# A change to a kernel

A Trainium2 kernel in raw Bass. Each change is traced through the code before it is run; then its result is given, and at the end why.

## The inputs

From the reference program:

~~~python
kernel_name = 'mk_seq_postln_d2_jaxref_r4_d9ccb4'
~~~

The reference program's inputs, by name, type and shape:

~~~text
L0_attn_x: float32 [4, 512, 512]
L0_attn_W_qkv: float32 [512, 3072]
L0_attn_W_out: float32 [2048, 512]
L0_attn_s: float32 [1, 8, 4]
L0_ffn_lut: float32 [16]
L0_ffn_gate_idx: int32 [1376, 512]
L0_ffn_up_idx: int32 [1376, 512]
L0_ffn_down_idx: int32 [512, 1376]
L1_attn_W_Q: float32 [32, 512, 64]
L1_attn_W_K: float32 [8, 512, 64]
L1_attn_W_V: float32 [8, 512, 64]
L1_attn_W_O: float32 [8, 64, 512]
L1_ffn_w_gate_up: float32 [4096, 512]
L1_ffn_w_proj: float32 [512, 2048]
~~~

## The kernel

This version passes the check below. Parts that the changes do not touch are left out, as marked.

~~~python
import itertools
from contextlib import ExitStack
import concourse.bass as bass
from concourse import mybir
ALU = mybir.AluOpType
ACT = mybir.ActivationFunctionType
AX = mybir.AxisListType
F32 = mybir.dt.float32
F32R = mybir.dt.float32r
BF16 = mybir.dt.bfloat16
U16 = mybir.dt.uint16
I32 = mybir.dt.int32
P = 128
B, L, D = 4, 512, 512
KT = D // P
QT = L // P
HD = 64
# ... lines 18 to 25 left out
INTER = 1376
IT = (INTER + P - 1) // P
LUT = 16
TW = 2 * KT * P + D
LUT_COLS = 2 * KT * INTER + IT * D
LUT_CHUNKS = 32
LC = LUT_COLS // LUT_CHUNKS
HID = 4 * D
HT = HID // P
Q_COLS = KT * 2 * HID + HT * D
# ... lines 36 to 40 left out
class Shared:
    def __init__(self, nc):
        self.nc = nc
        self.open = []
    def begin(self):
        self.open.append((ExitStack(), []))
    def semaphore(self, name):
        ctx, used = self.open[-1]
        used.append(ctx.enter_context(self.nc.semaphore(name)))
        return used[-1]
    def clear_old(self, sp):
        for sem in self.open[0][1]:
            sp.sem_clear(sem)
    def drop_old(self):
        self.open.pop(0)[0].close()
def stand(s, engine):
    engine.sem_inc(s.stood, 1)
# ... lines 58 to 77 left out
def first_attention(s, xT_hi, xT_lo):
    nc = s.nc
    with ExitStack() as ctx:
        sb = lambda name, shape, dt=F32: ctx.enter_context(nc.sbuf_tensor(name, shape, dt))
        sem = lambda name: s.semaphore(name)
        raw = sb("b_raw", [P, KT * GW])
        wq = [sb(f"b_wq_{n}", [P, KT, GW], F32R) for n in ("hi", "lo")]
        wo = [sb(f"b_wo_{n}", [P, NPAIR, D], F32R) for n in ("hi", "lo")]
# ... lines 86 to 98 left out
        pT = [sb(f"b_pT_{n}", [P, 2, L], F32R) for n in ("hi", "lo")]
        o32 = sb("b_o32", [P, L])
        o = [sb(f"b_o_{n}", [P, NPAIR, L], F32R) for n in ("hi", "lo")]
# ... lines 102 to 157 left out
        t_ready = sem("b_t_ready")
        t_hi = sem("b_t_hi")
        t_lo = sem("b_t_lo")
# ... lines 161 to 185 left out
        def _(sp):
# ... lines 187 to 190 left out
            def stack_queries(block_index, pair):
                lo, hi = slice(0, HD), slice(HD, P)
# ... lines 193 to 195 left out
            def stack_keys(block_index, par):
                lo, hi = slice(0, HD), slice(HD, P)
# ... lines 198 to 244 left out
            lo, hi = slice(0, HD), slice(HD, P)
# ... lines 246 to 259 left out
        def _(pe):
# ... lines 261 to 361 left out
            def scores(g, b, st, before):
# ... lines 363 to 376 left out
                for bank, t in zip(banks, tiles):
                    lo = max(0, t - 1) * P
# ... lines 379 to 446 left out
        def _(pool):
# ... lines 448 to 490 left out
            def weight_rest(count, part, whi, wlo):
                pool.wait_ge(raw_hi, count)
                nc.gpsimd.tensor_tensor(wlo, part, whi.bitcast(F32), ALU.subtract).then_inc(raw_lo, 1)
# ... lines 494 to 557 left out
        def _(act):
            def rope_evacuate(r, v_read):
# ... lines 560 to 564 left out
                nc.scalar.copy(rope_x[:], s.M[:]).then_inc(rope_in, 1)
# ... lines 566 to 593 left out
            def exponentials(g, b, st, before):
# ... lines 595 to 597 left out
                if c == 0 and (before or h >= 2):
                    act.wait_ge(t_ready, 4 * (GQ * u + h) - 4)
# ... lines 600 to 613 left out
            def weight_split(count, part, whi):
                act.wait_ge(raw_in, 16 * count)
                nc.scalar.copy(whi, part).then_inc(raw_hi, 1)
            def unit(g, b, before, this):
                u = B * g + b
                full, half = slice(0, P), slice(0, HD)
                for st in range(STEPS):
# ... lines 621 to 628 left out
                    if this if st >= 3 else before:
                        j = STEPS * u + st - 3
                        for i in range(2):
                            act.wait_ge(t_ready, 2 * j + 1 + i)
                            nc.scalar.copy(pT[0][:, i, :], s.T[:, i, :]).then_inc(t_hi, 1)
# ... lines 634 to 663 left out
            def turned_high(b, tiles=range(KT)):
                for kt in tiles:
                    n = KT * b + kt
                    act.wait_ge(xt_ready, n + 1)
                    nc.scalar.copy(xT_hi[:, kt, L * b:L * (b + 1)], turn_banks[n % nturn]).then_inc(xt_hi, 1)
# ... lines 669 to 673 left out
            nc.scalar.copy(ident_bf[:], s.ident[:]).then_inc(window_cast, 1)
# ... lines 675 to 693 left out
        def _(dve):
# ... lines 695 to 728 left out
            def normalise(pair):
                dve.wait_ge(rb_m, pair + 1)
                dve.wait_ge(o_add, 2 * pair + 2)
                nc.vector.tensor_tensor(o32[:], o32[:], s.M[:], ALU.mult).then_inc(o_norm, 1)
# ... lines 733 to 740 left out
            def v_split(v_index, par):
# ... lines 742 to 745 left out
                nc.vector.tensor_tensor(v[:, par, :, HD:P], mv, v[:, par, :, 0:HD].bitcast(F32),
                                        ALU.subtract).then_inc(v_done, 1)
            def unit(g, b, before, this):
                u = B * g + b
                full, half = slice(0, P), slice(0, HD)
                for st in range(STEPS):
# ... lines 752 to 755 left out
                    if this if st >= 3 else before:
                        for i in range(2):
                            dve.wait_ge(t_hi, 2 * (STEPS * u + st - 3) + 1 + i)
                            nc.vector.tensor_tensor(pT[1][:, i, :], s.T[:, i, :], pT[0][:, i, :].bitcast(F32),
                                                    ALU.subtract).then_inc(t_lo, 1)
# ... lines 761 to 809 left out
            def turned_low(b, tiles=range(KT)):
                for kt in tiles:
                    n = KT * b + kt
                    cols = slice(L * b, L * (b + 1))
                    dve.wait_ge(xt_hi, n + 1)
                    nc.vector.tensor_tensor(xT_lo[:, kt, cols], turn_banks[n % nturn], xT_hi[:, kt, cols].bitcast(F32),
                                            ALU.subtract).then_inc(xt_lo, 1)
# ... lines 817 to 831 left out
            nc.vector.tensor_tensor(first_l, first_x, first_h.bitcast(F32), ALU.subtract).then_inc(first_lo, 1)
            for b in range(2, B):
                turned_low(b)
            pairs = lut[:].rearrange("p (j two) -> p j two", two=2)
            nc.vector.tensor_tensor(lut_step[:], pairs[:, :, 1], pairs[:, :, 0], ALU.subtract).then_inc(lut_diff, 1)
# ... lines 837 to 839 left out
            for g in range(1, NKV):
                for b in range(B):
# ... lines 842 to 852 stand in the diff
        self.dev = sb("dev", [P, QT])
        self.rstd = sb("rstd", [P, QT])
        self.stats_done = sem("stats_done")
        self.mv_done = sem("mv_done")
        self.var_done = sem("var_done")
# ... lines 858 to 864 stand in the diff
def norm_stats(s, n, x_of, b, dve, half=None):
    nc = s.nc
    tiles = range(QT) if half is None else range(QT // 2 * half, QT // 2 * (half + 1))
    for t in tiles:
        nc.vector.bn_stats(n.stats[:, t, :], x_of(t)).then_inc(n.stats_done, 1)
    for t in tiles:
        dve.wait_ge(n.stats_done, QT * b + t + 1)
        stand(s, dve)
        nc.vector.bn_aggr(n.mv[:, t, :], n.stats[:, t, :]).then_inc(n.mv_done, 1)
    if half != 0:
        dve.wait_ge(n.mv_done, QT * b + QT)
        nc.vector.tensor_scalar(n.var[:], n.mv[:, :, 1], EPS, None, ALU.add).then_inc(n.var_done, 1)
def norm_apply(s, n, x_of, xn, b, dve, half=None):
    nc = s.nc
    if half != 1:
        dve.wait_ge(n.dev_done, b + 1)
        nc.vector.reciprocal(n.rstd[:], n.dev[:]).then_inc(n.rstd_done, 1)
        dve.wait_ge(n.rstd_done, b + 1)
    for t in range(QT) if half is None else range(QT // 2 * half, QT // 2 * (half + 1)):
        nc.vector.tensor_scalar(xn[:, t, :], x_of(t), n.mv[:, t, 0:1], n.rstd[:, t:t + 1],
                                ALU.subtract, ALU.mult).then_inc(n.xn_done, 1)
def norm_vector(s, n, x_of, xn, b, dve):
    norm_stats(s, n, x_of, b, dve)
# ... lines 888 to 905 stand in the diff
def transpose_tensor(s, n, xn, b, pe, tiles=range(KT)):
    nc = s.nc
    pe.wait_ge(n.xn_done, QT * b + QT)
    for kt in tiles:
        if kt >= 2:
            pe.wait_ge(n.t_lo, KT * b + kt - 1)
        for t in range(QT):
            last = nc.tensor.transpose(s.T[:, kt % 2, P * t:P * (t + 1)], xn[:, t, P * kt:P * (kt + 1)], s.ident[:])
        last.then_inc(n.t_ready, 1)
def transpose_scalar(s, n, xT, b, act):
    for kt in range(KT):
        act.wait_ge(n.t_ready, KT * b + kt + 1)
        s.nc.scalar.copy(xT[0][:, kt, :], s.T[:, kt % 2, :]).then_inc(n.t_hi, 1)
def transpose_vector(s, n, xT, b, dve, tiles=range(KT)):
    for kt in tiles:
        dve.wait_ge(n.t_hi, KT * b + kt + 1)
        s.nc.vector.tensor_tensor(xT[1][:, kt, :], s.T[:, kt % 2, :], xT[0][:, kt, :].bitcast(F32),
                                  ALU.subtract).then_inc(n.t_lo, 1)
# ... lines 924 to 929 left out
def pieces_of(b, it):
    n = IT * b + it
    return list(range(PIECES_FROM[n], PIECES_FROM[n + 1])) if 0 <= n < len(PIECES_PER) else []
WQ_PIECES = 8
WQ_COLS = KT * D // WQ_PIECES
def first_ffn(s, whi, wlo, wq_sum):
    nc = s.nc
    w32 = s.w32_d.rearrange("p c n -> p (c n)")
# ... lines 938 to 946 stand in the diff
# ... lines 947 to 952 left out
        w_hi = sem("d_w_hi")
        w_lo = sem("d_w_lo")
# ... lines 955 to 972 left out
# ... lines 973 to 980 stand in the diff
            return slice(TW * it, min(TW * (it + 1), LUT_COLS))
        @block.sync
        def _(sp):
            def load(it):
                sp.dma_start(wlo[:, weights_of(it)].bitcast(F32), w32[:, weights_of(it)]).then_inc(w_in[it % AHEAD], 16)
# ... lines 986 to 1000 left out
            for q in range(Q_PIECES):
                for it in range(IT - AHEAD):
                    if pieces_of(0, it)[0] == q:
                        sp.wait_ge(w_hi, it + 1)
                        load(it + AHEAD)
                if q == pieces_of(1, 0)[0]:
                    sp.dma_start(wq_sum[:], s.w_q_d[0].rearrange("p k n -> p (k n)")).then_inc(wq_in, 16)
# ... lines 1008 to 1017 left out
            for i in range(2):
# ... lines 1019 to 1025 stand in the diff
                    return mm3(nc, out, [(whi[:, c:c + w], wlo[:, c:c + w]) for c in cols],
                               [(xT[0][:, kt, :], xT[1][:, kt, :]) for kt in range(KT)])
                def finish(it):
                    k, c = width(it), TW * it + 2 * KT * width(it)
                    pe.wait_ge(h_lo, IT * b + it + 1)
                    for t in range(QT):
                        tok = slice(P * t, P * (t + 1))
                        last = mm3(nc, s.S[:, t, :], [(h[0][0:k, it % 2, tok], h[1][0:k, it % 2, tok])],
                                   [(whi[0:k, c:c + D], wlo[0:k, c:c + D])], it == 0, it == IT - 1)
                    last.then_inc(down_done, 1)
                def sums(pieces):
                    for q in pieces:
                        if q > 0:
                            pe.wait_ge(q_scaled, q)
                        pe.wait_ge(q_cast, q + 1)
                        nc.tensor.matmul(s.M[:, 0:QP], blocks[:], q_abs[:, q % Q_SLOTS, :],
                                         start=True, stop=True).then_inc(q_sum, 1)
                pe.wait_ge(n.t_lo, KT * b + KT)
                for it in range(IT):
                    w = width(it)
                    pieces = pieces_of(b, it - 1)
                    if b == 0:
                        pe.wait_ge(w_lo, it + 1)
                    project(s.T[0:w, it % 2, :], 0, it).then_inc(gate_ready, 1)
                    sums(pieces[0:1])
                    pe.wait_ge(h_done, IT * b + it)
                    project(s.O[0:w, :], 1, it).then_inc(up_ready, 1)
# ... lines 1053 to 1073 stand in the diff
                cols = weights_of(it)
                pool.wait_ge(w_hi, it + 1)
                nc.gpsimd.tensor_tensor(wlo[:, cols], wlo[:, cols].bitcast(F32), whi[:, cols].bitcast(F32),
                                        ALU.subtract).then_inc(w_lo, 1)
            weight_rest(0)
            weight_rest(1)
            for it in range(2, IT):
                weight_rest(it)
            pool.wait_ge(wq_in, 16)
            for i in range(WQ_PIECES * (GQ - 1)):
# ... lines 1084 to 1087 left out
                nc.gpsimd.tensor_tensor(wq_sum[:, cols], wq_sum[:, cols], wq_part[:], ALU.add).then_inc(wq_added, 1)
        @block.scalar
        def _(act):
            def weight_split(it):
                cols = weights_of(it)
                act.wait_ge(w_in[it % AHEAD], 16 * (it // AHEAD + 1))
# ... lines 1094 to 1100 stand in the diff
                    if IT * b + it > 0:
                        act.wait_ge(h_lo, IT * b + it)
# ... lines 1103 to 1109 stand in the diff
                        if q >= Q_SLOTS:
                            act.wait_ge(q_done, q - Q_SLOTS + 1)
                        nc.scalar.copy(q_w[:, q % Q_SLOTS, :], q_raw[:, q % 4, :])
# ... lines 1113 to 1131 stand in the diff
                                            ALU.mult, ALU.max).then_inc(q_scaled, 1)
                def quantise(q):
# ... lines 1134 to 1143 left out
                    nc.vector.tensor_tensor(t, t, a, ALU.subtract).then_inc(q_step, 1)
# ... lines 1145 to 1149 left out
                for it in range(IT):
# ... lines 1151 to 1155 left out
                    dve.wait_ge(silu_done, IT * b + it + 1)
                    dve.wait_ge(up_ready, IT * b + it + 1)
                    nc.vector.tensor_tensor(silu[0:w, :], silu[0:w, :], s.O[0:w, :], ALU.mult).then_inc(h_done, 1)
                    for q in pieces[1:2]:
                        scale(q)
# ... lines 1161 to 1186 stand in the diff
E_SLOTS = 6
# ... lines 1188 to 1190 left out
def e_projection(n):
# ... lines 1192 to 1194 left out
    g = E_PAIRS * (n // E_STEPS) + j
# ... lines 1196 to 1202 stand in the diff
    at = E_TURNED.get(st)
    return (b + 1, at[1]) if at and at[0] == place else None
def e_out(n):
    b, st = divmod(n, E_STEPS)
# ... lines 1207 to 1210 left out
def second_attention(s, w, pool_of_rows):
    nc = s.nc
# ... lines 1213 to 1220 stand in the diff
        hi = sb("e_hi", [P, L], F32R)
        lo = sb("e_lo", [P, L], F32R)
# ... lines 1223 to 1227 left out
        pT = [sb(f"e_pT_{m}", [P, 2, L], F32R) for m in ("hi", "lo")]
        o = [sb(f"e_o_{m}", [P, E_SLOTS, L], F32R) for m in ("hi", "lo")]
# ... lines 1230 to 1238 left out
        w_hi = sem("e_w_hi")
        w_lo = [sem(f"e_w_lo_{x}") for x in "qkvo"]
# ... lines 1241 to 1258 left out
        t_ready = sem("e_t_ready")
        t_hi = sem("e_t_hi")
        t_lo = sem("e_t_lo")
# ... lines 1262 to 1273 left out
        def _(sp):
# ... lines 1275 to 1284 left out
            sp.wait_ge(w_lo[1], 1)
            sp.dma_start(probs[:, 0], s.w_o_d).then_inc(w_in[2], 16)
            s.clear_old(sp)
            for g in range(B * E_PAIRS):
# ... lines 1289 to 1292 left out
                for head, rows in enumerate((LOW, HIGH)):
                    for to in (LOW, HIGH):
                        dst += [kh[to, g % 2, head, :], kl[to, g % 2, head, :]]
                        srcs += [hi[rows, :], lo[rows, :]]
# ... lines 1297 to 1299 left out
        def _(pe):
            freed = []
            def project(name, g, first, last, bank):
                b, j = divmod(g, E_PAIRS)
# ... lines 1304 to 1310 stand in the diff
                for p in range(first, last):
                    ins = nc.tensor.matmul(bank, *products[p], start=p == 0, stop=p == len(products) - 1)
                if last == len(products):
                    if name == "v":
                        ins.then_inc(vT_ready, 1)
                        freed.append((vT_in, g + 1))
                    else:
# ... lines 1318 to 1330 stand in the diff
                for t in range(QT):
                    last = nc.tensor.transpose(s.M[:, P * t:P * (t + 1)], vT[:, P * t:P * (t + 1)], s.ident[:])
                last.then_inc(v_m, 1)
                freed.append((v_done, g + 1))
            def turn_spread(g):
                pe.wait_ge(*freed.pop())
# ... lines 1337 to 1342 left out
            def project_out(b, t, bank):
                tok = slice(P * t, P * (t + 1))
                if b == 0:
                    pe.wait_ge(w_lo[3], 1)
# ... lines 1347 to 1369 left out
            def transposes(m):
# ... lines 1371 to 1373 left out
                for i in range(2):
                    kt = 2 * c + i
                    if m > 0:
                        pe.wait_ge(t_lo, 2 * m - 1 + i)
# ... lines 1378 to 1380 left out
                    last.then_inc(t_ready, 1)
            def values(m):
# ... lines 1383 to 1388 left out
                for i in range(2):
                    pe.wait_ge(t_lo, 2 * m + 1 + i)
# ... lines 1391 to 1395 left out
            def step(n):
# ... lines 1397 to 1408 left out
                if e_out(n):
                    b, t = e_out(n)
                    pe.wait_ge(*freed.pop())
                    project_out(b, t, s.M[:])
                    freed.append((x_added, QT * b + t + 1))
# ... lines 1414 to 1417 left out
                if e_pair(n, 0, 7) is not None:
# ... lines 1419 to 1432 stand in the diff
                project(name, 0, 0, 12, bank)
            pe.wait_ge(m_in, 1)
            turn_v(0)
            for n in range(E_ALL + 4):
                step(n)
# ... lines 1438 to 1440 left out
        def _(pool):
            def qk_rest(r):
                pool.wait_ge(qk_hi, r + 1)
                nc.gpsimd.tensor_tensor(lo[:], m32, hi[:].bitcast(F32), ALU.subtract).then_inc(qk_lo, 1)
# ... lines 1445 to 1450 left out
            def o_rest(g):
# ... lines 1452 to 1460 stand in the diff
                if e_pair(n, 0, 6) is not None:
# ... lines 1462 to 1468 left out
        def _(act):
            def evacuate(name, g, bank):
# ... lines 1471 to 1482 left out
                if r > 0:
# ... lines 1484 to 1490 stand in the diff
                nc.scalar.activation(nm[:, m % 2, :], mx[:, m % 2, :], ACT.Copy, scale=-SCALE).then_inc(nm_ready, 1)
            def exponentials(m):
                head, c = divmod(m, 2)
                g = head // 2
                if c == 0 and head >= 2:
                    act.wait_ge(t_ready, 4 * head - 4)
                if m % 4 == 0 and g >= 2:
                    act.wait_ge(rden_done, g - 1)
                if c == 0 and head < 2:
                    act.wait_ge(w_lo[2 if head else 3], 1)
# ... lines 1501 to 1520 left out
            def weight_split(i):
# ... lines 1522 to 1530 stand in the diff
                evacuate(name, 0, bank)
            weight_split(3)
            for n in range(E_ALL + 5):
# ... lines 1534 to 1538 left out
                if 0 <= n - 3 < E_ALL:
                    for i in range(2):
                        act.wait_ge(t_ready, 2 * (n - 3) + 1 + i)
                        nc.scalar.copy(pT[0][:, i, :], s.T[:, i, :]).then_inc(t_hi, 1)
                if e_turned(n, "a"):
                    turned_high(*e_turned(n, "a"), s.M[:])
# ... lines 1545 to 1548 left out
                if e_projection(n):
# ... lines 1550 to 1564 stand in the diff
                mv = s.M[:].rearrange("p (t h d) -> p t h d", t=QT, h=2)
# ... lines 1566 to 1570 left out
                nc.vector.tensor_tensor(v[:, g % 2, :, :, HD:P], mv, v[:, g % 2, :, :, 0:HD].bitcast(F32),
                                        ALU.subtract).then_inc(v_done, 1)
# ... lines 1573 to 1590 left out
            def normalise(g):
# ... lines 1592 to 1594 left out
                nc.vector.tensor_tensor(of, of, s.M[:], ALU.mult).then_inc(o_norm, 1)
            def add_output(b, t, bank):
                xt = s.x[:, QT * b + t, :]
# ... lines 1598 to 1620 stand in the diff
            weight_rest(3)
            dve.wait_ge(consts, 5)
            for n in range(E_ALL + 4):
# ... lines 1624 to 1626 left out
                if 0 <= n - 3 < E_ALL:
                    for i in range(2):
                        dve.wait_ge(t_hi, 2 * (n - 3) + 1 + i)
                        nc.vector.tensor_tensor(pT[1][:, i, :], s.T[:, i, :], pT[0][:, i, :].bitcast(F32),
                                                ALU.subtract).then_inc(t_lo, 1)
# ... lines 1632 to 1637 left out
                if e_out(n):
                    add_output(*e_out(n), s.M[:])
                if e_pair(n, 1, -2) is not None:
                    v_split(e_pair(n, 1, -2))
                if e_pair(n, 0, 7) is not None:
                    normalise(e_pair(n, 0, 7))
                if e_turned(n, "c"):
                    turned_low(*e_turned(n, "c"), s.M[:])
                if b + 1 < B:
                    norm(b + 1, st)
            for t in range(QT):
                add_output(B - 1, t, s.S[:, t, :])
TC = 2 * KT * P + D
def last_ffn(s, w):
    nc = s.nc
# ... lines 1653 to 1663 stand in the diff
        square = sb("f_square", [P, L])
# ... lines 1665 to 1688 left out
        block = ctx.enter_context(nc.Block())
        @block.sync
        def _(sp):
            for it in range(HT):
# ... lines 1693 to 1695 left out
                    sp.wait_ge(widened, it - 1)
# ... lines 1697 to 1703 stand in the diff
        @block.tensor
        def _(pe):
            def batch(b, after):
                def project(out, col):
                    for kt in range(KT):
                        lhs = w[:, col + P * kt:col + P * (kt + 1)]
                        nc.tensor.matmul(out, lhs, xT[0][:, kt, :], start=kt == 0, stop=False)
                        last = nc.tensor.matmul(out, lhs, xT[1][:, kt, :], start=False, stop=kt == KT - 1)
                    return last
                def finish(it):
                    pe.wait_ge(h_lo, HT * b + it + 1)
                    rhs = w[:, TC * (it + 1) - D:TC * (it + 1)]
                    for t in range(QT):
                        tok = slice(P * t, P * (t + 1))
                        nc.tensor.matmul(s.S[:, t, :], h[0][:, it % 2, tok], rhs, start=it == 0, stop=False)
# ... lines 1719 to 1725 stand in the diff
                    project(s.T[:, it % 2, :], TC * it).then_inc(gate_ready, 1)
                    pe.wait_ge(h_done, HT * b + it)
                    project(s.O[:], TC * it + KT * P).then_inc(up_ready, 1)
                    if it == 1:
# ... lines 1730 to 1740 stand in the diff
                    last = nc.tensor.matmul(s.M[:, 2 * t:2 * t + 2], squares[:, P * t:P * (t + 1)], ones[:],
# ... lines 1742 to 1755 stand in the diff
                    pool.wait_ge(squares_done, HT * b + it)
                    out = squares if it == 0 else square
                    ins = nc.gpsimd.tensor_tensor(out[:], h32[:, it % 2, :], h32[:, it % 2, :], ALU.mult)
                    ins.then_inc(squared, 1)
                    pool.wait_ge(squared, HT * b + it + 1)
                    if it == 0:
# ... lines 1762 to 1773 stand in the diff
                act.wait_ge(raw_in[it % 2], 16 * (it // 2 + 1))
                nc.scalar.copy(w[:, TC * it:TC * (it + 1)], raw[:, it % 2, :]).then_inc(widened, 1)
            def batch(b, before, after):
                for it in range(HT):
                    if not before and it + 2 < HT:
                        widen(it + 2)
                    act.wait_ge(gate_ready, HT * b + it + 1)
                    nc.scalar.activation(silu[:], s.T[:, it % 2, :], ACT.Silu).then_inc(silu_done, 1)
                    act.wait_ge(h_done, HT * b + it + 1)
# ... lines 1783 to 1801 stand in the diff
        @block.vector
        def _(dve):
            nc.vector.memset(ones[:], 1.0).then_inc(ones_done, 1)
            def batch(b, before, after):
                for it in range(HT):
                    dve.wait_ge(silu_done, HT * b + it + 1)
                    dve.wait_ge(up_ready, HT * b + it + 1)
                    if it >= 2:
                        dve.wait_ge(squares_done, HT * b + it - 1)
                    nc.vector.tensor_tensor(h32[:, it % 2, :], silu[:], s.O[:], ALU.mult).then_inc(h_done, 1)
                    dve.wait_ge(h_hi, HT * b + it + 1)
# ... lines 1813 to 1840 stand in the diff
def build(nc, a, out):
    with ExitStack() as ctx:
# ... lines 1843 to 1847 left out
        s.cos_d, s.sin_d, s.ident_d, s.window_d = a["cos"], a["sin"], a["ident"], a["window"]
# ... lines 1849 to 1851 left out
        s.stood = ctx.enter_context(nc.semaphore("stood"))
        s.S = ctx.enter_context(nc.psum_tensor("S", [P, QT, L], F32))
        s.T = ctx.enter_context(nc.psum_tensor("T", [P, 2, L], F32))
        s.O = ctx.enter_context(nc.psum_tensor("O", [P, L], F32))
        s.M = ctx.enter_context(nc.psum_tensor("M", [P, L], F32))
        s.x = ctx.enter_context(nc.sbuf_tensor("x", [P, B * QT, D], F32))
        s.ident = ctx.enter_context(nc.sbuf_tensor("ident", [P, P], F32))
        with ExitStack() as c:
            xT_hi = c.enter_context(nc.sbuf_tensor("xT_hi", [P, KT, B * L], F32R))
            xT_lo = c.enter_context(nc.sbuf_tensor("xT_lo", [P, KT, B * L], F32R))
# ... lines 1862 to 1881 stand in the diff
    turn = np.concatenate([np.arange(0, 16), np.arange(32, 48), np.arange(16, 32), np.arange(48, 64)])
    heads = i["L0_attn_W_qkv"].reshape(D, (GQ + 2) * NKV, HD)
# ... lines 1884 to 1896 left out
    for it in range(IT):
# ... lines 1898 to 1939 left out
~~~

## The check

Each version is built for the chip and then run in the instruction-level simulator with its race detector on. The run must end, and the outputs must be finite and agree with the reference within bounds. A version can fail by a data race, a semaphore race, a deadlock, NaN or inf, wrong values, a read of memory that it has not written, or a refusal by the build. The simulator fills memory that was never written with NaN and refuses most reads of bytes that still belong to an earlier tile. The race detector takes semaphore waits and drains, with what follows from them, as order. Queue order serves between TensorE's matmuls and transposes, except in the row-tile case below; on another engine it does not order a compute instruction's write after an earlier compute instruction's read, whatever the distance. It also counts as data races, when nothing orders them, two engines on one PSUM bank and 32-partition quadrant, reads included; two matmuls from different row tiles of one tiling mode into one bank and quadrant; and two Pool instructions in which different Q7 cores both read or both write the same 16 partitions, the cores being counted from each operand's start partition. A wait on an engine's compute instruction covers its earlier compute instructions. Most reads of SBUF or PSUM bytes last written under another tensor's name are refused, padding included.

## Change 1, to the kernel above

~~~diff
--- before.py
+++ after.py
@@ -842,11 +842,9 @@
                     unit(g, b, True, True)
             unit(NKV, 0, True, False)
 class Norm:
-    def __init__(self, nc, ctx, name, keeps=True, semaphore=None):
-        self.keeps = keeps
+    def __init__(self, nc, ctx, name):
         sb = lambda n, shape, dt=F32: ctx.enter_context(nc.sbuf_tensor(f"{name}n_{n}", shape, dt))
-        semaphore = semaphore or (lambda n: ctx.enter_context(nc.semaphore(n)))
-        sem = lambda n: semaphore(f"{name}n_{n}")
+        sem = lambda n: ctx.enter_context(nc.semaphore(f"{name}n_{n}"))
         self.stats = sb("stats", [P, QT, 6])
         self.mv = sb("mv", [P, QT, 2])
         self.var = sb("var", [P, QT])
@@ -858,7 +856,6 @@
         self.dev_done = sem("dev_done")
         self.rstd_done = sem("rstd_done")
         self.xn_done = sem("xn_done")
-        self.kept = sem("kept")
         self.t_ready = sem("t_ready")
         self.t_hi = sem("t_hi")
         self.t_lo = sem("t_lo")
@@ -888,18 +885,13 @@
     norm_apply(s, n, x_of, xn, b, dve)
 NORM_IT = 3
 def norm_between(s, n, xn, b, dve, step, x_of=None):
-    x_of = x_of or (lambda t: s.x[:, QT * b + t, :])
+    x_of = x_of or (lambda t: s.x[:, QT * (b % B) + t, :])
     if step in (0, 1):
         norm_stats(s, n, x_of, b, dve, step)
     if step in (3, 4):
-        if step == 3 and n.keeps:
-            dve.wait_ge(n.kept, QT * b)
         norm_apply(s, n, x_of, xn, b, dve, step - 3)
-def norm_keep(s, n, xn, b, pool):
-    for t in range(QT):
-        pool.wait_ge(n.xn_done, QT * b + t + 1)
-        stand(s, pool)
-        s.nc.gpsimd.tensor_copy(s.x[:, QT * b + t, :], xn[:, t, :]).then_inc(n.kept, 1)
+def rows_of(s, b):
+    return s.x[:, QT * (b % B):QT * (b % B + 1), :]
 def norm_scalar(s, n, b, act):
     act.wait_ge(n.var_done, b + 1)
     s.nc.scalar.activation(n.dev[:], n.var[:], ACT.Sqrt).then_inc(n.dev_done, 1)
@@ -938,9 +930,8 @@
     with ExitStack() as ctx:
         sb = lambda name, shape, dt=F32: ctx.enter_context(nc.sbuf_tensor(name, shape, dt))
         sem = lambda name: s.semaphore(name)
-        n = Norm(nc, ctx, "d", keeps=False, semaphore=sem)
+        n, xT = s.norm, s.xT
         wq_part = sb("d_wq_part", [P, WQ_COLS])
-        xT = [sb(f"d_xT_{m}", [P, KT, L], F32R) for m in ("hi", "lo")]
         silu = sb("d_silu", [P, L])
         h = [sb(f"d_h_{m}", [P, 2, L], F32R) for m in ("hi", "lo")]
         q_raw = sb("d_q_raw", [P, 4, QP])
@@ -973,8 +964,6 @@
         wq_part_in = sem("d_wq_part_in")
         wq_added = sem("d_wq_added")
         block = ctx.enter_context(nc.Block())
-        def rows_of(b):
-            return s.x[:, QT * b:QT * (b + 1), :]
         def width(it):
             return min(P, INTER - P * it)
         def weights_of(it):
@@ -1019,7 +1008,7 @@
                 sp.wait_ge(q_out[i], 16 * (Q_PIECES // 2))
         @block.tensor
         def _(pe):
-            def batch(b, after):
+            def batch(b):
                 def project(out, base, it):
                     w = width(it)
                     cols = [TW * it + (base * KT + kt) * w for kt in range(KT)]
@@ -1053,21 +1042,18 @@
                     sums(pieces[1:2])
                     if it == 1:
                         pe.wait_ge(x_added, QT * b)
-                    if after and it == IT - 1:
+                    if it == IT - 1:
                         pe.wait_ge(silu_done, IT * b + IT)
-                        transpose_tensor(s, n, rows_of(b + 1), b + 1, pe, (0, 1))
+                        transpose_tensor(s, n, rows_of(s, b + 1), b + 1, pe, (0, 1))
                     if it >= 1:
                         finish(it - 1)
                     sums(pieces[2:])
-                if after:
-                    transpose_tensor(s, n, rows_of(b + 1), b + 1, pe, (2, 3))
+                transpose_tensor(s, n, rows_of(s, b + 1), b + 1, pe, (2, 3))
                 finish(IT - 1)
             pe.wait_ge(blocks_cast, 1)
-            transpose_tensor(s, n, rows_of(0), 0, pe)
-            batch(0, True)
-            for b in range(1, B - 1):
-                batch(b, True)
-            batch(B - 1, False)
+            transpose_tensor(s, n, rows_of(s, 0), 0, pe)
+            for b in range(B):
+                batch(b)
         @block.gpsimd
         def _(pool):
             def weight_rest(it):
@@ -1094,7 +1080,7 @@
                 nc.scalar.copy(whi[:, cols], wlo[:, cols].bitcast(F32)).then_inc(w_hi, 1)
             act.wait_ge(blocks_in, 16)
             nc.scalar.copy(blocks[:], q_raw[:, 0, 0:P]).then_inc(blocks_cast, 1)
-            def batch(b, after):
+            def batch(b):
                 for it in range(IT):
                     w = width(it)
                     act.wait_ge(gate_ready, IT * b + it + 1)
@@ -1103,7 +1089,7 @@
                     nc.scalar.activation(silu[0:w, :], s.T[0:w, it % 2, :], ACT.Silu).then_inc(silu_done, 1)
                     act.wait_ge(h_done, IT * b + it + 1)
                     nc.scalar.copy(h[0][0:w, it % 2, :], silu[0:w, :]).then_inc(h_hi, 1)
-                    if after and it == IT - 1:
+                    if it == IT - 1:
                         transpose_scalar(s, n, xT, b + 1, act)
                     for q in pieces_of(b, it):
                         act.wait_ge(q_in[q % 4], 16 * (q // 4 + 1))
@@ -1113,19 +1099,17 @@
                         nc.scalar.activation(q_abs[:, q % Q_SLOTS, :], q_raw[:, q % 4, :], ACT.Abs).then_inc(q_cast, 1)
                     if b == 0 and it + 2 < IT:
                         weight_split(it + 2)
-                    if after and it == NORM_IT + 1:
+                    if it == NORM_IT + 1:
                         norm_scalar(s, n, b + 1, act)
             weight_split(0)
             weight_split(1)
             norm_scalar(s, n, 0, act)
             transpose_scalar(s, n, xT, 0, act)
-            batch(0, True)
-            for b in range(1, B - 1):
-                batch(b, True)
-            batch(B - 1, False)
+            for b in range(B):
+                batch(b)
         @block.vector
         def _(dve):
-            def batch(b, after):
+            def batch(b):
                 def scale(q):
                     dve.wait_ge(q_sum, q + 1)
                     nc.vector.tensor_scalar(q_scale[:], s.M[:, 0:QP], 1.0 / GROUP, QUANT_MIN,
@@ -1161,26 +1145,23 @@
                     dve.wait_ge(h_hi, IT * b + it + 1)
                     nc.vector.tensor_tensor(h[1][0:w, it % 2, :], silu[0:w, :], h[0][0:w, it % 2, :].bitcast(F32),
                                             ALU.subtract).then_inc(h_lo, 1)
-                    if after and it == IT - 1:
+                    if it == IT - 1:
                         transpose_vector(s, n, xT, b + 1, dve, (0, 1))
                     for q in pieces[1:2]:
                         quantise(q)
                     for q in pieces[2:]:
                         scale(q)
                         quantise(q)
-                    if after:
-                        norm_between(s, n, rows_of(b + 1), b + 1, dve, it - NORM_IT)
-                if after:
-                    transpose_vector(s, n, xT, b + 1, dve, (2, 3))
+                    norm_between(s, n, rows_of(s, b + 1), b + 1, dve, it - NORM_IT)
+                transpose_vector(s, n, xT, b + 1, dve, (2, 3))
                 dve.wait_ge(down_done, IT * b + IT)
                 for t in range(QT):
                     xt = s.x[:, QT * b + t, :]
                     nc.vector.tensor_tensor(xt, xt, s.S[:, t, :], ALU.add).then_inc(x_added, 1)
-            norm_vector(s, n, lambda t: s.x[:, t, :], rows_of(0), 0, dve)
+            norm_vector(s, n, lambda t: s.x[:, t, :], rows_of(s, 0), 0, dve)
             transpose_vector(s, n, xT, 0, dve)
-            for b in range(B - 1):
-                batch(b, True)
-            batch(B - 1, False)
+            for b in range(B):
+                batch(b)
 E_STEPS = 2 * NKV
 E_ALL = B * E_STEPS
 E_PAIRS = NKV // 2
@@ -1196,7 +1177,7 @@
     return (name, g) if g < B * E_PAIRS else None
 def e_turned(n, place):
     b, st = divmod(n, E_STEPS)
-    if b + 1 >= B:
+    if b >= B:
         return None
     if st == 9 and place == "c":
         return b + 1, 2
@@ -1213,8 +1194,7 @@
     with ExitStack() as ctx:
         sb = lambda name, shape, dt=F32: ctx.enter_context(nc.sbuf_tensor(name, shape, dt))
         sem = lambda name: s.semaphore(name)
-        n_ = Norm(nc, ctx, "e", keeps=False, semaphore=sem)
-        xT = [sb(f"e_xT_{m}", [P, KT, L], F32R) for m in ("hi", "lo")]
+        n_, xT = s.norm, s.xT
         wq_sum = pool_of_rows
         vT, m32 = wq_sum[:, 0:L], wq_sum[:, L:2 * L]
         o32 = wq_sum[:, 2 * L:4 * L].rearrange("p (two n) -> p two n", two=2)
@@ -1304,7 +1284,7 @@
                 i = "qkv".index(name)
                 cols = slice(P * j, P * (j + 1))
                 if first == 0:
-                    pe.wait_ge(n_.t_lo, KT * (b + 1))
+                    pe.wait_ge(n_.t_lo, KT * (B + b + 1))
                     if freed:
                         pe.wait_ge(*freed.pop())
                 products = [(w[a][:, i, kt, cols], xT[x][:, kt, :]) for kt in range(KT) for a, x in ((0, 0), (0, 1), (1, 0))]
@@ -1318,13 +1298,13 @@
                         ins.then_inc(m_ready, 1)
                         freed.append((m_in, 2 * g + "qk".index(name) + 1))
             def turn_x(b, kt):
-                pe.wait_ge(n_.xn_done, QT * (b + 1))
+                pe.wait_ge(n_.xn_done, QT * (B + b + 1))
                 pe.wait_ge(*freed.pop())
                 for t in range(QT):
-                    last = nc.tensor.transpose(s.M[:, P * t:P * (t + 1)], s.x[:, QT * b + t, P * kt:P * (kt + 1)],
+                    last = nc.tensor.transpose(s.M[:, P * t:P * (t + 1)], rows_of(s, b)[:, t, P * kt:P * (kt + 1)],
                                                s.ident[:])
                 last.then_inc(n_.t_ready, 1)
-                freed.append((n_.t_lo, KT * b + kt + 1))
+                freed.append((n_.t_lo, KT * (B + b) + kt + 1))
             def turn_v(g):
                 pe.wait_ge(*freed.pop())
                 pe.wait_ge(vT_in, g + 1)
@@ -1419,14 +1399,6 @@
                     turn_spread(e_pair(n, 0, 7))
                 if e_turned(n, "c"):
                     turn_x(*e_turned(n, "c"))
-            pe.wait_ge(n_.xn_done, QT)
-            for kt in range(KT):
-                if kt >= 2:
-                    pe.wait_ge(n_.t_lo, kt - 1)
-                for t in range(QT):
-                    last = nc.tensor.transpose(s.T[:, kt % 2, P * t:P * (t + 1)], s.x[:, t, P * kt:P * (kt + 1)],
-                                               s.ident[:])
-                last.then_inc(n_.t_ready, 1)
             for name, bank in (("q", s.M[:]), ("k", s.O[:]), ("v", s.S[:, 3, :])):
                 freed.clear()
                 pe.wait_ge(w_lo["qkv".index(name)], 1)
@@ -1452,9 +1424,6 @@
                 pool.wait_ge(o_hi, g + 1)
                 nc.gpsimd.tensor_tensor(o[1][:, g % E_SLOTS, :], o32[:, g % 2, :],
                                         o[0][:, g % E_SLOTS, :].bitcast(F32), ALU.subtract).then_inc(o_lo, 1)
-            pool.wait_ge(w_hi, 1)
-            nc.gpsimd.tensor_tensor(w[1][:, 0].rearrange("p k n -> p (k n)"), wq_sum[:],
-                                    w[0][:, 0].rearrange("p k n -> p (k n)").bitcast(F32), ALU.subtract).then_inc(w_lo[0], 1)
             qk_rest(0)
             qk_rest(1)
             for n in range(E_ALL + 5):
@@ -1484,7 +1453,7 @@
                     act.wait_ge(stacked, 192 * (r // 2) + 64 * (r % 2))
                 nc.scalar.copy(hi[:], m32).then_inc(qk_hi, 1)
             def turned_high(b, kt, bank):
-                act.wait_ge(n_.t_ready, KT * b + kt + 1)
+                act.wait_ge(n_.t_ready, KT * (B + b) + kt + 1)
                 nc.scalar.copy(xT[0][:, kt, :], bank).then_inc(n_.t_hi, 1)
             def negated_maximum(m):
                 act.wait_ge(mx_done, m + 1)
@@ -1522,9 +1491,6 @@
                 act.wait_ge(w_in[i - 1], 16)
                 nc.scalar.copy(w[0][:, i], probs[:, (i - 1) % 2]).then_inc(w_hi, 1)
             nc.scalar.copy(w[0][:, 0].rearrange("p k n -> p (k n)"), wq_sum[:]).then_inc(w_hi, 1)
-            norm_scalar(s, n_, 0, act)
-            for kt in range(KT):
-                turned_high(0, kt, s.T[:, kt % 2, :])
             weight_split(1)
             weight_split(2)
             for name, bank in (("q", s.M[:]), ("k", s.O[:]), ("v", s.S[:, 3, :])):
@@ -1550,15 +1516,15 @@
                     evacuate(*e_projection(n), s.M[:])
                 if e_turned(n, "c"):
                     turned_high(*e_turned(n, "c"), s.M[:])
-                if st == 2 and b + 1 < B:
-                    norm_scalar(s, n_, b + 1, act)
+                if st == 2 and b < B:
+                    norm_scalar(s, n_, B + b + 1, act)
         @block.vector
         def _(dve):
             flat = s.S[:].rearrange("p t n -> p (t n)")
             diagonal = [flat[:, 0:1280].rearrange("p (i n) -> p i n", i=2)[:, :, 0:P],
                         flat[:, 768:2048].rearrange("p (i n) -> p i n", i=2)[:, :, 512:640]]
             def turned_low(b, kt, bank):
-                dve.wait_ge(n_.t_hi, KT * b + kt + 1)
+                dve.wait_ge(n_.t_hi, KT * (B + b) + kt + 1)
                 nc.vector.tensor_tensor(xT[1][:, kt, :], bank, xT[0][:, kt, :].bitcast(F32),
                                         ALU.subtract).then_inc(n_.t_lo, 1)
             def v_split(g):
@@ -1598,23 +1564,23 @@
                 dve.wait_ge(out_m, QT * b + t + 1)
                 nc.vector.tensor_tensor(xt, xt, bank, ALU.add).then_inc(x_added, 1)
             def norm(b, st):
-                x_of = lambda t: s.x[:, QT * b + t, :]
+                x_of = lambda t: rows_of(s, b)[:, t, :]
                 if st in (0, 1):
-                    norm_stats(s, n_, x_of, b, dve, st)
+                    norm_stats(s, n_, x_of, B + b, dve, st)
                 if st in (4, 5):
-                    norm_apply(s, n_, x_of, s.x[:, QT * b:QT * (b + 1), :], b, dve, st - 4)
+                    norm_apply(s, n_, x_of, rows_of(s, b), B + b, dve, st - 4)
             def weight_rest(i):
                 dve.wait_ge(w_hi, i + 1)
                 nc.vector.tensor_tensor(w[1][:, i], probs[:, (i - 1) % 2], w[0][:, i].bitcast(F32),
                                         ALU.subtract).then_inc(w_lo[i], 1)
-            norm_vector(s, n_, lambda t: s.x[:, t, :], s.x[:, 0:QT, :], 0, dve)
+            dve.wait_ge(w_hi, 1)
+            nc.vector.tensor_tensor(w[1][:, 0].rearrange("p k n -> p (k n)"), wq_sum[:],
+                                    w[0][:, 0].rearrange("p k n -> p (k n)").bitcast(F32), ALU.subtract).then_inc(w_lo[0], 1)
             nc.vector.memset(ignore[:], IGNORE).then_inc(consts, 1)
             for t in range(QT - 1):
                 nc.vector.memset(s.S[:, t, P * (t + 1):L], IGNORE).then_inc(consts, 1)
             dve.wait_ge(causal_in, 16)
             nc.vector.tensor_copy(causal[:], spread[:].rearrange("p t h d -> p (t h d)")[:, 0:P].bitcast(I32)).then_inc(consts, 1)
-            for kt in range(KT):
-                turned_low(0, kt, s.T[:, kt % 2, :])
             weight_rest(1)
             weight_rest(2)
             v_split(0)
@@ -1653,11 +1619,9 @@
     with ExitStack() as ctx:
         sb = lambda name, shape, dt=F32: ctx.enter_context(nc.sbuf_tensor(name, shape, dt))
         sem = lambda name: ctx.enter_context(nc.semaphore(name))
-        n = Norm(nc, ctx, "f")
-        n2 = Norm(nc, ctx, "f2", keeps=False)
-        xn = sb("f_xn", [P, QT, D])
+        n, xT = s.norm, s.xT
+        n2 = Norm(nc, ctx, "f2")
         y = sb("f_y", [P, QT, D])
-        xT = [sb(f"f_xT_{m}", [P, KT, L], F32R) for m in ("hi", "lo")]
         silu = sb("f_silu", [P, L])
         h32 = sb("f_h32", [P, 2, L])
         h = [sb(f"f_h_{m}", [P, 2, L], F32R) for m in ("hi", "lo")]
@@ -1697,7 +1661,7 @@
                 per = TC // QP
                 sp.dma_start(raw[:, it % 2, :].rearrange("p (q n) -> p q n", q=per),
                              s.wq_d[per * it:per * (it + 1)].rearrange("q p n -> p q n")).then_inc(raw_in[it % 2], 16)
-            with sp.Fori(0, B) as b:
+            for b in range(B):
                 sp.wait_ge(n2.xn_done, QT * b + QT)
                 sp.dma_start(s.out_d[b].rearrange("(t p) d -> p t d", p=P), y[:]).then_inc(stored, 16)
             sp.wait_ge(stored, 16 * B)
@@ -1719,7 +1683,7 @@
                         last = nc.tensor.matmul(s.S[:, t, :], h[1][:, it % 2, tok], rhs, start=False,
                                                 stop=it == HT - 1)
                     last.then_inc(down_done, 1)
-                pe.wait_ge(n.t_lo, KT * b + KT)
+                pe.wait_ge(n.t_lo, KT * (2 * B + b + 1))
                 for it in range(HT):
                     if isinstance(b, int) and b == 0:
                         pe.wait_ge(widened, it + 1)
@@ -1730,11 +1694,11 @@
                         pe.wait_ge(x_added, QT * b)
                     if after and it == HT - 1:
                         pe.wait_ge(silu_done, HT * b + HT)
-                        transpose_tensor(s, n, xn, b + 1, pe, (0, 1))
+                        transpose_tensor(s, n, rows_of(s, b + 1), 2 * B + b + 1, pe, (0, 1))
                     if it >= 1:
                         finish(it - 1)
                 if after:
-                    transpose_tensor(s, n, xn, b + 1, pe, (2, 3))
+                    transpose_tensor(s, n, rows_of(s, b + 1), 2 * B + b + 1, pe, (2, 3))
                 finish(HT - 1)
                 pe.wait_ge(squares_done, HT * (b + 1))
                 for t in range(QT):
@@ -1742,14 +1706,13 @@
                                             start=True, stop=True)
                 last.then_inc(sums_ready, 1)
             pe.wait_ge(ones_done, 1)
-            transpose_tensor(s, n, xn, 0, pe)
             batch(0, True)
-            with pe.Fori(1, B - 1) as b:
+            for b in range(1, B - 1):
                 batch(b, True)
             batch(B - 1, False)
         @block.gpsimd
         def _(pool):
-            def batch(b, after):
+            def batch(b):
                 pool.wait_ge(sums_ready, b)
                 for it in range(HT):
                     pool.wait_ge(h_done, HT * b + it + 1)
@@ -1762,12 +1725,8 @@
                         pool.sem_inc(squares_done, 1)
                     else:
                         nc.gpsimd.tensor_tensor(squares[:], squares[:], square[:], ALU.add).then_inc(squares_done, 1)
-                    if after and it == NORM_IT + 4:
-                        norm_keep(s, n, xn, b + 1, pool)
-            norm_keep(s, n, xn, 0, pool)
-            with pool.Fori(0, B - 1) as b:
-                batch(b, True)
-            batch(B - 1, False)
+            for b in range(B):
+                batch(b)
         @block.scalar
         def _(act):
             def widen(it):
@@ -1783,19 +1742,17 @@
                     nc.scalar.copy(h[0][:, it % 2, :], h32[:, it % 2, :]).then_inc(h_hi, 1)
                     if it == NORM_IT + 1:
                         if after:
-                            norm_scalar(s, n, b + 1, act)
+                            norm_scalar(s, n, 2 * B + b + 1, act)
                         if before:
                             norm_scalar(s, n2, b - 1, act)
                 if after:
-                    transpose_scalar(s, n, xT, b + 1, act)
+                    transpose_scalar(s, n, xT, 2 * B + b + 1, act)
                 act.wait_ge(ms_done, b + 1)
                 nc.scalar.activation(rms[:], ms[:], ACT.Sqrt).then_inc(rms_done, 1)
             widen(0)
             widen(1)
-            norm_scalar(s, n, 0, act)
-            transpose_scalar(s, n, xT, 0, act)
             batch(0, False, True)
-            with act.Fori(1, B - 1) as b:
+            for b in range(1, B - 1):
                 batch(b, True, True)
             batch(B - 1, True, False)
             norm_scalar(s, n2, B - 1, act)
@@ -1813,28 +1770,25 @@
                     nc.vector.tensor_tensor(h[1][:, it % 2, :], h32[:, it % 2, :], h[0][:, it % 2, :].bitcast(F32),
                                             ALU.subtract).then_inc(h_lo, 1)
                     if after:
-                        norm_between(s, n, xn, b + 1, dve, it - NORM_IT)
+                        norm_between(s, n, rows_of(s, b + 1), 2 * B + b + 1, dve, it - NORM_IT)
                     if before:
                         norm_between(s, n2, y, b - 1, dve, it - NORM_IT, lambda t: y[:, t, :])
                 if after:
-                    transpose_vector(s, n, xT, b + 1, dve)
+                    transpose_vector(s, n, xT, 2 * B + b + 1, dve)
                 dve.wait_ge(sums_ready, b + 1)
                 nc.vector.tensor_scalar(ms[:], s.M[:, 0:2 * QT].rearrange("p (t o) -> p t o", o=2)[:, :, 0],
                                         1.0 / HID, RMS_EPS, ALU.mult, ALU.add).then_inc(ms_done, 1)
                 dve.wait_ge(rms_done, b + 1)
                 nc.vector.reciprocal(rrms[:], rms[:]).then_inc(rrms_done, 1)
                 dve.wait_ge(rrms_done, b + 1)
-                dve.wait_ge(n.kept, QT * b + QT)
                 dve.wait_ge(stored, 16 * b)
                 stand(s, dve)
                 for t in range(QT):
                     nc.vector.scalar_tensor_tensor(y[:, t, :], s.S[:, t, :], rrms[:, t:t + 1], s.x[:, QT * b + t, :],
                                                    ALU.mult, ALU.add).then_inc(x_added, 1)
                 dve.wait_ge(x_added, QT * b + QT)
-            norm_vector(s, n, lambda t: s.x[:, t, :], xn, 0, dve)
-            transpose_vector(s, n, xT, 0, dve)
             batch(0, False, True)
-            with dve.Fori(1, B - 1) as b:
+            for b in range(1, B - 1):
                 batch(b, True, True)
             batch(B - 1, True, False)
             norm_vector(s, n2, lambda t: y[:, t, :], y, B - 1, dve)
@@ -1862,20 +1816,23 @@
             s.begin()
             first_attention(s, xT_hi, xT_lo)
         with ExitStack() as kept:
-            wq_sum = kept.enter_context(nc.sbuf_tensor("wq_sum", [P, KT * D], F32))
+            s.norm = Norm(nc, kept, "x")
+            s.xT = [kept.enter_context(nc.sbuf_tensor(f"xT_one_{m}", [P, KT, L], F32R)) for m in ("hi", "lo")]
+            with ExitStack() as inner:
+                wq_sum = inner.enter_context(nc.sbuf_tensor("wq_sum", [P, KT * D], F32))
+                with ExitStack() as c:
+                    whi, wlo = (c.enter_context(nc.sbuf_tensor(f"ffn_{n}", [P, LUT_COLS], F32R)) for n in ("hi", "lo"))
+                    s.begin()
+                    first_ffn(s, whi, wlo, wq_sum)
+                    s.drop_old()
+                with ExitStack() as c:
+                    w = [c.enter_context(nc.sbuf_tensor(f"w2_{n}", [P, 4, KT, D], F32R)) for n in ("hi", "lo")]
+                    s.begin()
+                    second_attention(s, w, wq_sum)
+                    s.drop_old()
             with ExitStack() as c:
-                whi, wlo = (c.enter_context(nc.sbuf_tensor(f"ffn_{n}", [P, LUT_COLS], F32R)) for n in ("hi", "lo"))
-                s.begin()
-                first_ffn(s, whi, wlo, wq_sum)
-                s.drop_old()
-            with ExitStack() as c:
-                w = [c.enter_context(nc.sbuf_tensor(f"w2_{n}", [P, 4, KT, D], F32R)) for n in ("hi", "lo")]
-                s.begin()
-                second_attention(s, w, wq_sum)
-                s.drop_old()
-        with ExitStack() as c:
-            w = c.enter_context(nc.sbuf_tensor("ternary", [P, Q_COLS], F32R))
-            last_ffn(s, w)
+                w = c.enter_context(nc.sbuf_tensor("ternary", [P, Q_COLS], F32R))
+                last_ffn(s, w)
 def _lay_out(i):
     import numpy as np
     f32 = np.float32
~~~

### Trace

1. The diff, hunk by hunk.
- `Norm` loses `keeps`, `semaphore` and `kept`; its semaphores now always come from `ctx`.
- `norm_between` reads `s.x` rows at `b % B`; `norm_keep` goes; a global `rows_of(s, b)` wraps modulo B.
- `first_ffn`: `n, xT = s.norm, s.xT`; `after` is dropped, so all four batches prepare batch b+1, and b=3 prepares rows of batch 0 with norm index 4.
- `second_attention`: shared norm and xT, indices offset by B; initial norm and transposes removed; `e_turned` runs for b=3; the rest of w[0] moves from Pool to Vector.
- `last_ffn`: shared norm, indices offset by 2B; `xn`, `xT` and the initial norm go; `Fori` becomes a Python `range`.
- `build`: the "x" Norm and `xT_one` live in `kept`; `wq_sum` in `inner`.

2. Row hazard in `first_ffn` at b=3. `norm_between(s, n, rows_of(s, 4), 4, dve, it - 3)` runs at it=3..7 on `s.x[:, 0:4]`. Those rows were finished by batch 0's `x_added` adds on the Vector engine. Is bn_stats ordered after the adds? The adds of b=0 are Vector; the PE waits `x_added, QT * b` at it==1 of b=1, then `finish(0)`, and so on; down_done of b=1 is waited by Vector. By b=3 Vector has waited on `down_done, IT*2` for b=2, whose PE passed `x_added, 8`. That closes read-after-write through semaphores.

3. In-place normalise of rows 0 at b=3. `norm_apply` writes `s.x[:,0:4]`; the residual of `first_ffn` was already added. The residual in this model is post-norm: batch b's normalised rows are added to (`xt = s.x; xt + s.S`). Formerly `second_attention` normalised rows 0 in place with `norm_vector(... s.x[:, 0:QT, :])`. Same rows, same operation, moved earlier. Values agree.

4. Norm counts. `norm_stats(b=4)` waits `stats_done >= 4*4+t+1`: prior batches 0..3 gave 16 increments. Then b=4 in halves: step 0 tiles 0,1 wait 17,18; step 1 tiles 2,3 wait 19,20, and `mv_done 20`, `var_done` 5. `norm_scalar(s, n, 4, act)` at it==4 waits var_done 5; dev_done 5. Apply at it 6, 7 waits dev_done 5. xn_done 20. Consistent.
WAR on `n.var`: Vector writes var(b+1) after Scalar read var(b); `dev_done` was waited by Vector in apply(b). On `dev`: Scalar writes dev(b+1) after waiting var_done, which follows Vector's wait on rstd_done. Both close.

5. transpose in `first_ffn` at b=3. PE at it==IT-1=10 waits `silu_done, 11*3+11=44`, then `transpose_tensor(..., 4, pe, (0,1))`, waiting xn_done 20, writing s.T banks 0,1. Scalar at it=10 does `transpose_scalar(s, n, xT, 4, act)` for all 4 kt: waits t_ready 17..20, writes `xT[0]`. The batch 3 `project` for it=10 has already been issued on PE before the transposes, so xT is free once t_ready comes: "A wait on an engine's compute instruction covers its earlier compute instructions". PE then `finish(9)`, `transpose_tensor (2,3)` waits t_lo 4*4+1=17 and 18, produced by `transpose_vector(..., (0,1))` at it=10. Vector then does (2,3) after the loop. No cycle: Vector's (0,1) follows h_lo for it=10, after which `finish(10)` can proceed. Good.
T banks: does bank 0 (it=10, index 0) get read by silu it=10 first? silu_done 44 waits for it. Bank 1 by silu it=9. Closes.

6. Does PE hang at the end of b=3? `finish(10)` waits h_lo 44; down_done 44 for Vector. Pieces are unaffected by the change. x_added reaches 16.

7. Entry of `second_attention`. Blocks end between stages: xT holds batch 0 turned, t_lo = 20. `project` for b=0 waits `t_lo >= KT*(B+0+1) = 20`. Satisfied. Race-wise the blocks are separate (`nc.Block()`), and whether its end is a full barrier is in the library, yet every other tensor crosses it (s.x, wq_sum, w). t_lo 20 itself gives the PE an order after Vector's subtract, which waited t_hi, covering Scalar's copies.

8. Removed block in PE's preamble: `pe.wait_ge(n_.xn_done, QT)` and the T transposes. Is T used later with a wait depending on it? `transposes(m)` waits `t_lo` of e only when m>0. The first use of T at m=0 after earlier block's T reads: Vector's `turned` subtract on T banks for kt 2,3 produced t_lo 19, 20; project waits 20 on PE. Closes.

9. The w[0] rest: Vector now does `dve.wait_ge(w_hi, 1)` then writes `w[1][:, 0]` from `wq_sum`, incrementing w_lo[0]. w_hi has a first increment by Scalar `copy(w[0][:,0], wq_sum)`. Was wq_sum also overwritten by `vT, m32, o32` views? Scalar's `evacuate` writes m32 or vT after m_ready, which PE signals after `pe.wait_ge(w_lo[0],1)` for "q" first. So Vector's read precedes the first write. With v: after w_lo[2], later on the PE queue after q. Closes. Pool's `qk_rest(0)` reads m32 after qk_hi. Fine.
Legality: Vector tensor_tensor with two SBUF inputs at partition 0, start quadrants equal. F32R output, as the existing rest used. Pool formerly did the same to the same shape.

10. `w_lo` wait by SP: `sp.wait_ge(w_lo[1], 1)` then overwrites `probs[:,0]`; unchanged. `s.clear_old(sp)` clears the previous stage's semaphores after that wait. Previously the d-norm's semaphores were in that list; now `s.norm`'s come from `kept`, so they are not cleared and hold 20. That is what the offsets need. And the e-norm's semaphores: `n_` uses the same ones. Does dropping the old list still release enough? Semaphore count drops. Good.

11. `e_turned` for b=3: `b >= B` returns None; n runs to E_ALL+4, so b=4 in the tail gives None. For b=3 st=9 place "c" it returns (4, 2). The other return gives (b+1, at[1]). So turn_x(4, kt) runs: waits `xn_done, QT*(B+4+1)=36`. Is xn 36 reached? Norm in e: `if b + 1 < B: norm(b + 1, st)` in Vector near the end of the step loop. This line appears in the printed part as context: "if b + 1 < B:\n norm(b + 1, st)", unchanged by the diff.

12. With that guard, Vector calls norm(b+1) for b=0,1,2 only, giving norm indices B+1..B+3 = 5,6,7. xn_done after those: 4*8 = 32. turn_x(4,...) waits 36: `pe.wait_ge(n_.xn_done, QT * (B + b + 1))` with b=4 is 4*9=36. Is the guard's b the step's b as in Scalar? Scalar's hunk has `if st == 2 and b < B: norm_scalar(s, n_, B + b + 1, act)`, changed from `b + 1 < B`; at b=3 it waits `var_done, B+4+1 = 9`. Only 8 come from Vector. The guard on Vector was not updated.13. Does any other line produce the missing values? The only producers of `var_done` in this stage are `norm_stats` calls in Vector's `norm(b, st)`; the preamble's `norm_vector` was removed, and its index 0 was taken over by `first_ffn`'s norm 4. Vector's definition of its step b is left out, but the guard `b + 1 < B` bounds the argument at 3 whatever the definition. So `norm(4, ...)` never runs, and var_done stops at 5 (norms 0..4) + 3 = 8.

14. The hang by hand. Scalar at a step with b=3, st=2 calls `norm_scalar(s, n_, 8, act)`: `act.wait_ge(n.var_done, 9)` against 8. Scalar then never issues `exponentials`, the `pT[0]` copies or `t_hi` of later steps. Vector stops on `dve.wait_ge(o_low, ...)`, PE on `o_add`, and Pool on its inputs. Even without Scalar, PE's `turn_x(4, 2)` would wait xn_done 36 against 32. For comparison a middle trip, b=1: Vector runs norm(2), index 6, var_done 7; Scalar waits 4+1+1+1=7. It meets.

15. Remaining places. `rows_of(s, 4)` maps to rows 0 and would be legal. `last_ffn` expects `t_lo >= 4*(8+0+1)=36` at b=0, which also needs norm 8 from the attention tail; it is not reached. Its loops no longer use `Fori`; with `range(1, B - 1)` giving 1 and 2, indices are plain integers and `isinstance(b, int) and b == 0` still picks the first batch only. Dropping `kept` is sound as far as printed: Pool no longer copies rows into `s.x`, and Vector's later reads of `s.x` follow its own writes through `xn_done`, PE's transposes and `t_hi`. Space: `last_ffn` loses `f_xn`, and the rest moves between scopes, so no growth shows.

16. Could an earlier failure precede it? Steps 2 to 9 closed the new accesses of `first_ffn` and of the attention's entry by waits. Nothing found there is a race, and the builder sees legal operands. The wait that no increment can meet, `var_done >= 9`, is certain on every schedule. The forecast is a deadlock in the second attention's last batch, from the Vector guard `if b + 1 < B` left behind while Scalar and `e_turned` moved to `b < B`.

Verdict before the run: it deadlocks (chance of passing: 3 in 100).

### Result

The version deadlocked.

~~~text
DeadlockException: Deadlock detected!
simulate(): machine quiescent with 15 timeline(s) still parked — deadlock:
  Core 0: ACT waits for DVE, DVE waits for ACT.
  Core 0: ACT is stuck at I-29820 (Activation, kernel.py:897): xn_var_done (Sem162) is 8 and must be >= 9. DVE I-33531 (TensorScalarPtr, kernel.py:873) would add 1, but comes 135 instructions after I-30756, where DVE is stuck; 2 mor
~~~

## Trying a fix

Steps 11 to 14 found this: ACT's `xn_var_done` is 8 and needs 9, the wait of `norm_scalar(s, n_, 8, act)`. The DVE instruction offered is beyond its own stall. The repair must run Vector's `norm(4, st)`, so its guard needs Scalar's bound, `b < B`.

~~~diff
--- before.py
+++ after.py
@@ -1610,5 +1610,5 @@
                 if e_turned(n, "c"):
                     turned_low(*e_turned(n, "c"), s.M[:])
-                if b + 1 < B:
+                if b < B:
                     norm(b + 1, st)
             for t in range(QT):
~~~

`norm(4, st)` takes index 8 on rows 0 to 3, raising `var_done` to 9 and `xn_done` to 36, which Scalar and `turn_x(4, kt)` await. Its turns bring `t_lo` to 36, the first wait of `last_ffn`. Batch 0's attention outputs are likely added well before those steps. The remaining risk is a fault in `last_ffn`, which the deadlock hid: its start has lost several waits, and its rows are now normalised in place. Chance of passing: 84 in 100.

The patched version passed the check.

The pass confirms that the missing norm was the fault and that `last_ffn` finds its count; the patched version was not run on a chip. The patch cures the fault, adds no order beyond the missing work and gives up no part of the change. The check shows no other place that needs mending. One correction: "the first wait of `last_ffn`" is false, since PE waits on `ones_done` before `t_lo`. The tail timing rests on left-out lines.

## Why change 1 failed

On every trip whose guard lets a wait run, the producer must be able to bring the semaphore to the count awaited; equal guards are one way to ensure it, and the one that this code uses. In the passing kernel Scalar and Vector both had `b + 1 < B`, which kept the counts paired. The change widened Scalar's and the one in `e_turned`, but not Vector's. A chip would hang too: the Trainium skill on debugging hangs lists unsatisfiable semaphore waits as a cause (not run).

The trace in hindsight. Steps 12 to 14 decided it.

- Step 2: "`down_done, IT*2` for b=2" is false. The wait is `IT * b + IT`, so 33; 22 belongs to b=1. Its conclusion stands.
- Step 7: "every other tensor crosses it (s.x, wq_sum, w)" is false. `build` opens the `w2` tensors only after `first_ffn`, and tensors such as `d_silu` belong to that stage alone. The order that the step draws from `t_lo` does not need this.
- Step 10: "hold 20" is too broad. `xn_done` and `t_lo` stand at 20, but `var_done` stands at 5.
- Step 16: "no increment can meet" needs a reason that the step leaves out. `last_ffn` holds three further `var_done` increments, but they are on Vector, behind its blocked point, so none of them can run.

Step 9 leans on the left-out body of `evacuate`. Step 14's "Pool on its inputs" is not confirmed. The `xn_done` wait of 36 against 32 in step 12 has the same cause, and the patched version supplies it.

To carry over. When a change lets a loop's last trip prepare one more item, compare the guards on every engine that produces or waits for that item, and count each shared semaphore through that trip.
